# A change to a kernel

A Trainium2 kernel in raw Bass. Each change is traced through the code before it is run; then its result is given, and at the end why.

## The inputs

From the reference program:

~~~python
kernel_name = 'mk_adaln_d1_jaxref_r4_1663d6'
~~~

The reference program's inputs, by name, type and shape:

~~~text
L0_attn_hidden_states: float32 [2, 2048, 512]
L0_attn_in_proj_w: float32 [2048, 512]
L0_attn_conv_w: float32 [1024, 1, 4]
L0_attn_conv_b: float32 [1024]
L0_attn_x_proj_w: float32 [160, 1024]
L0_attn_dt_proj_w: float32 [1024, 128]
L0_attn_dt_proj_b: float32 [1024]
L0_attn_A_log: float32 [1024, 16]
L0_attn_D: float32 [1024]
L0_attn_out_proj_w: float32 [512, 1024]
L0_ffn_factors: float32 [8, 512, 512]
L0_ffn_bias: float32 [512]
L0_c: float32 [2, 512]
L0_wmod: float32 [512, 3072]
~~~

## The kernel

This version passes the check below. Parts that the changes do not touch are left out, as marked.

~~~python
from contextlib import ExitStack
import itertools
import math
import concourse.bass as bass
from concourse import mybir
F32 = mybir.dt.float32
ALU = mybir.AluOpType
ACT = mybir.ActivationFunctionType
P = 128
BATCH, SEQ, DIM = 2, 2048, 512
E, N, TAPS, RANK_DT = 1024, 16, 4, 128
RANK = 8
EPS = 1e-5
ROWS = 256
LB = ROWS // P
CHUNKS = BATCH * SEQ // ROWS
KD = DIM // P
KE = E // P
PAIRS = KE // 2
UNITS = N * PAIRS
STEPS = UNITS // 2
BANKS = 3
QUAD = 4
QUADS = UNITS // QUAD
# ... lines 25 to 30 stand in the diff
M_AT = (2, 2)
IN_AT = ((2, 3, 4, 5, 7, 8, 9, 10), (1, 3, 4, 5, 8, 9, 10, 11))
TAP_AT = ({5: 0, 7: 1, 10: 2, 12: 3}, {5: 0, 7: 1, 11: 2, 13: 3})
ADD_AT = ({6: 0, 8: 1, 11: 2, 13: 3}, {6: 0, 8: 1, 12: 2, 14: 3})
SILU_AT = ({7: 0, 9: 1, 12: 2, 14: 3}, {8: 0, 10: 1, 14: 2, 16: 3})
P_RING = 8
U_PAIRS = 3
H_TILES, Z_TILES = 3, 3
DT_PAIRS = 5
EVERY_POOL = (2, 2, 1, 1, 2, 2, 1, 2, 2, 2, 2, 1, 2, 2, 1, 1)
FIRST_POOL = (2, 2, 1, 1, 2, 1, 1, 1, 1, 1, 1, 1, 1, 1, 1, 1)
FOLD_POOL = (2, 2, 1, 1, 1, 1, 2, 1, 2, 2, 2, 1, 2, 2, 1, 1)
PER = CHUNKS // BATCH
POOLED = FIRST_POOL + FOLD_POOL + EVERY_POOL * (CHUNKS - 2)
FINAL = CHUNKS - 1
CONV_B, DT_B, SKIP, A_AT = TAPS, TAPS + 1, TAPS + 2, TAPS + 3
CHAN = A_AT + N
SA, CA, SB, CB = range(4)
# ... lines 49 to 51 left out
A_JOBS, A_FREES, C_JOBS = (6, 6), 4, 7
# ... lines 53 to 56 left out
def wait(eng, sem, value):
    if value > 0:
        eng.wait_ge(sem, value)
# ... lines 60 to 69 left out
def on_pool(quad):
    return range(POOLED[quad]) if closes_pair(quad) else range(QUAD - POOLED[quad], QUAD)
def on_dve(unit):
    quad, i = quad_of(unit)
    return i not in on_pool(quad)
def ends_pool(unit):
    quad, i = quad_of(unit)
# ... lines 77 to 94 left out
def carries_after(unit):
    return CARRIED_COUNT[unit]
# ... lines 97 to 101 left out
def slot_table():
    slots, slot = [], 0
    for k in POOLED:
        if slot + k > P_RING:
            slot = 0
        slots.append(slot)
        slot += k
    return slots
FIRST_SLOT = slot_table()
def slots_of(quad):
    return range(FIRST_SLOT[quad], FIRST_SLOT[quad] + POOLED[quad])
def turned_before(quad):
    before = quad - 1
    while before >= 0 and set(slots_of(quad)).isdisjoint(slots_of(before)):
        before -= 1
    return before + 1
def build(nc, x, win_m, xp_t, dt_t, wo_t, chan, cond_t, wmod, factors, bias, out):
    x_rows = x.rearrange("b (n t p) d -> b n p t d", t=LB, p=P)
    out_rows = out.rearrange("b (n t p) d -> b n p t d", t=LB, p=P)
    xp_v = xp_t.rearrange("(k p) r -> p k r", p=P)
    wo_v = wo_t.rearrange("(k p) d -> p k d", p=P)
    wmod_v = wmod.rearrange("(k p) (j d) -> j p k d", p=P, j=MODS)
# ... lines 124 to 128 left out
    with ExitStack() as ctx:
        def sb(name, shape):
            return ctx.enter_context(nc.sbuf_tensor(name, shape, F32))
        def bank(name):
            return ctx.enter_context(nc.psum_tensor(name, [P, 512], F32))
        def sem(name):
            return ctx.enter_context(nc.semaphore(name))
        win_h = [sb(f"win_h{i}", [P, KD, P]) for i in range(H_TILES)]
        win_z = [sb(f"win_z{i}", [P, KD, P]) for i in range(Z_TILES)]
# ... lines 138 to 140 left out
        ffn = sb("ffn", [P, KD, DIM])
        ident = sb("ident", [P, P])
# ... lines 143 to 146 left out
        mods = sb("mods", [P, 4, KD, BATCH])
        cond = sb("cond", [P, KD, BATCH])
        cond_s = sb("cond_s", [P, KD, BATCH])
        cond_h = sb("cond_h", [P, KD, BATCH])
        small = sb("small", [P, 3, LB])
        bias_in = sb("bias_in", [P, KD])
        bias_col = sb("bias_col", [P, KD, BATCH])
        xa = sb("xa", [P, LB, DIM])
        hT = [sb(f"hT{i}", [P, KD, ROWS]) for i in range(H_RING)]
# ... lines 156 to 158 left out
        hist = [sb(f"hist{i}", [P, KE, TAPS - 1]) for i in range(BATCH)]
        tanh_s = sb("tanh_s", [P, 512])
        hc = sb("hc", [P, KE, ROWS])
        dtr = tanh_s[:, 0:ROWS]
        bc_s = tanh_s[0:2 * N, ROWS:2 * ROWS]
# ... lines 164 to 166 left out
        dt = sb("dt", [P, DT_PAIRS, 2, ROWS])
        u = sb("u", [P, U_PAIRS, 2, ROWS])
        b_all = sb("b_all", [P, N, ROWS])
        c_all = sb("c_all", [P, N, ROWS])
        ub = sb("ub", [P, UB_RING, QUAD, 2, ROWS])
        state_p = sb("state_p", [P, P_RING, 2, ROWS])
        sc_d = sb("sc_d", [P, D_RING, 2, ROWS])
        skipped = sb("skipped", [P, 2, 2, ROWS])
        carry = sb("carry", [P, N, KE])
        seam = sb("seam", [P, N, KE])
        column = sb("column", [P, N, KE])
        y_rows = sb("y_rows", [P, LB, E])
        xc = sb("xc", [P, LB, DIM])
        yg = sb("yg", [P, KE, ROWS])
        z2 = pre_z[:, 0:LB * DIM].rearrange("p (t d) -> p t d", t=LB)
        stat_c = sb("stat_c", [P, LB, 6])
# ... lines 183 to 191 stand in the diff
        cond_all = xc[:, :, :].rearrange("p t d -> p (t d)").rearrange("p (k b q) -> p k b q", k=KD, b=BATCH)
        decay = [bank(f"decay{i}") for i in range(BANKS)]
        y_bank = bank("y_bank")
        bank_a = [bank(f"bank_a{i}") for i in range(2)]
        bank_c = [bank(f"bank_c{i}") for i in range(2)]
        ub_made, decay_made, scanned = sem("ub_made"), sem("decay_made"), sem("scanned")
        turned_d, turned_p = sem("turned_d"), sem("turned_p")
        multiplied, pooled, carried = sem("multiplied"), sem("pooled"), sem("carried")
        skip_turned, y_copied = sem("skip_turned"), sem("y_copied")
        ub_seamed, seam_decay, seam_made, marked = sem("ub_seamed"), sem("seam_decay"), sem("seam_made"), sem("marked")
        seam_added, column_made = sem("seam_added"), sem("column_made")
        a_full = [sem(f"a_full{i}") for i in range(2)]
        a_free = [sem(f"a_free{i}") for i in range(2)]
        c_full = [sem(f"c_full{i}") for i in range(2)]
        c_free = [sem(f"c_free{i}") for i in range(2)]
        xa_loaded, bn_a, stats_a, norm_a, z_a = sem("xa_loaded"), sem("bn_a"), sem("stats_a"), sem("norm_a"), sem("z_a")
        pre_made, tap_done, tapped, diag_made, tanh_h_made, skip_made = sem("pre_made"), sem("tap_done"), sem("tapped"), sem("diag_made"), sem("tanh_h_made"), sem("skip_made")
        pair_read = sem("pair_read")
        dt_made, u_made = sem("dt_made"), sem("u_made")
        h_loaded = [sem(f"h_loaded{i}") for i in range(H_TILES)]
        z_loaded = [sem(f"z_loaded{i}") for i in range(Z_TILES)]
        h_used, z_used = sem("h_used"), sem("z_used")
        bc_stored, h_copied = sem("bc_stored"), sem("h_copied")
        b_loaded = [sem(f"b_loaded{i}") for i in range(2)]
        c_loaded = [sem(f"c_loaded{i}") for i in range(2)]
        fac_added = sem("fac_added")
        ffn_loaded, bias_loaded, ffn_stored = sem("ffn_loaded"), sem("bias_loaded"), sem("ffn_stored")
        wo_scaled, ffn_scaled = sem("wo_scaled"), sem("ffn_scaled")
        wo_kept, wo_stored, ffn_kept, gate_turned = sem("wo_kept"), sem("wo_stored"), sem("ffn_kept"), sem("gate_turned")
        xc_loaded, bn_c, stats_c, norm_c, z_c = sem("xc_loaded"), sem("bn_c"), sem("stats_c"), sem("norm_c"), sem("z_c")
        tanh_g_made, out_stored = sem("tanh_g_made"), sem("out_stored")
        small_loaded, xp_loaded, wo_loaded = sem("small_loaded"), sem("xp_loaded"), sem("wo_loaded")
# ... lines 224 to 230 stand in the diff
        mods_made, rows_abs, rows_sign, rows_made, ident_set = sem("mods_made"), sem("rows_abs"), sem("rows_sign"), sem("rows_made"), sem("ident_set")
        a_jobs, a_frees, c_jobs = A_JOBS[0] * CHUNKS, A_FREES * CHUNKS, C_JOBS * (CHUNKS - 1)
# ... lines 233 to 238 stand in the diff
            if pairs == 1:
                eng.wait_ge(u_first, 1)
            else:
                wait(eng, u_made, pairs - 1)
# ... lines 243 to 246 left out
        def _(sp):
            def load_stage(j):
                if j >= 2:
                    sp.wait_ge(stage_used[j % 2], j // 2)
                sp.dma_start(staged[j % 2], wmod_v[STAGED[j]]).then_inc(stage_loaded[j % 2], 16)
            def store_bc(c, par):
                sp.wait_ge(a_free[1], A_FREES * c + 4)
                sp.dma_start(bc_dram[par].rearrange("i (n r) -> (i n) r", n=N), bc_s[:, :]).then_inc(bc_stored, 16)
            def load_b(c, par, h):
                if c:
                    sp.wait_ge(ub_made, QUADS * c - 2 * (1 - h) - 1)
                    wait(sp, column_made, SEAM_COLUMNS * seam_count(c - 1))
                sp.wait_ge(bc_stored, 16 * c + 16)
                n0 = h * N // 2
                src = bc_dram[par, 0:1, n0 * ROWS:(n0 + N // 2) * ROWS].to_broadcast([P, N * ROWS // 2])
                sp.dma_start(b_all[:, n0:n0 + N // 2, :].rearrange("p n r -> p (n r)"), src).then_inc(b_loaded[h], 16)
            def load_c(c, par, h):
                if c:
                    sp.wait_ge(multiplied, products_after(UNITS * c - (1 if h else N // 2 + 1)))
                    sp.wait_ge(pooled, QUADS * c - 2 * (1 - h))
# ... lines 267 to 269 left out
                sp.dma_start(c_all[:, n0:n0 + N // 2, :].rearrange("p n r -> p (n r)"), src).then_inc(c_loaded[h], 16)
# ... lines 271 to 400 left out
            for t in range(LB):
                sp.wait_ge(c_free[t], c_jobs + 2)
                sp.dma_start(rows_of(out_rows, FINAL)[:, t, :], xc[:, t, :]).then_inc(out_stored, 16)
# ... lines 404 to 406 left out
        def _(pool):
            pool.memset(ident[:, :], 1.0).then_inc(ident_set, 1)
            pool.wait_ge(ident_set, 1)
            pool.affine_select(out=ident[:, :], in_=ident[:, :], compare_op=ALU.is_equal, fill=0.0, base=0,
                               pattern=[[-1, P]], channel_multiplier=1).then_inc(consts_made, 1)
# ... lines 412 to 416 left out
            last.then_inc(consts_made, 1)
            pool.wait_ge(ident_set, 2)
            def deviations(c, mv, nrm, done, normed, used):
                pool.wait_ge(done, c + 1)
                wait(pool, used, c)
# ... lines 422 to 428 left out
            def make_u(c, q):
                pair, k = PAIRS * c + q, slice(2 * q, 2 * q + 2)
                pool.wait_ge(dt_made, pair + 1)
                pool.tensor_tensor(u[:, pair % U_PAIRS, :, :], dt[:, pair % DT_PAIRS, :, :], hc[:, k, :], ALU.mult).then_inc(u_made, 1)
            def carry_seam(c, half):
                es = slice(KE // 2 * half, KE // 2 * (half + 1))
                pool.wait_ge(seam_decay, 2 * seam_count(c) - 1 + half)
                pool.wait_ge(carried, carries_after(UNITS * (c - 1) + N * es.stop // 2 - 1))
                part = carry[:, :, es]
                pool.tensor_tensor(part, part, seam[:, :, es], ALU.mult).then_inc(seam_made, 1)
            def add_column(c, qs, columns, ns=slice(0, N)):
# ... lines 440 to 442 left out
                part = carry[:, ns, es]
                pool.tensor_tensor(part, part, column[:, ns, es], ALU.add).then_inc(seam_added, 1)
            def make_ub(quad):
                c, g = quad // QUADS, quad % QUADS
                q, n, slot = QUAD * g // N, QUAD * g % N, quad % UB_RING
                if n == 0 or quad == 1:
                    wait_u(pool, PAIRS * c + q + 1)
                if quad == N // QUAD:
# ... lines 451 to 453 left out
                wait(pool, scanned, QUAD * (quad - UB_RING + 1))
                pool.tensor_tensor(ub[:, slot, :, :, :],
                                   u[:, (PAIRS * c + q) % U_PAIRS, :, :].unsqueeze(1).to_broadcast([P, QUAD, 2, ROWS]),
                                   b_all[:, n:n + QUAD, :].unsqueeze(2).to_broadcast([P, QUAD, 2, ROWS]),
                                   ALU.mult).then_inc(ub_made, 1)
            def multiply_c(quad):
                c, g = quad // QUADS, quad % QUADS
                n = QUAD * g % N
                if quad == 0:
                    pool.wait_ge(c_first, 16)
                elif g < N // QUAD:
                    pool.wait_ge(c_loaded[2 * n // N], 16 * c + 16)
                last = QUAD * quad + on_pool(quad)[-1]
                pool.wait_ge(scanned, last + 1)
                pool.wait_ge(carried, carries_after(last))
                k, slot, n = POOLED[quad], FIRST_SLOT[quad], n + on_pool(quad)[0]
                part = state_p[:, slot:slot + k, :, :]
                pool.tensor_tensor(part, part, c_all[:, n:n + k, :].unsqueeze(2).to_broadcast([P, k, 2, ROWS]),
                                   ALU.mult).then_inc(pooled, 1)
            def add_factor(r):
                pool.wait_ge(ffn_loaded, 16)
                wait(pool, fac_added, 16 * (r - 1))
                pool.dma_start(ffn[:, :, :], fac_v[r], accum_op=ALU.add).then_inc(fac_added, 16)
            def keep_wo(i):
                if i == 0:
                    pool.wait_ge(wo_loaded, 16)
                    pool.wait_ge(rows_made, BATCH)
                wait(pool, wo_stored, 16 * i)
                pool.tensor_tensor(spare[2], wo[:, 2 * i:2 * i + 2, :], ga[:, 1:2, :].to_broadcast([P, 2, DIM]),
                                   ALU.mult).then_inc(wo_kept, 1)
            def scale_wo(i):
                pool.wait_ge(wo_kept, i + 1)
                part = wo[:, 2 * i:2 * i + 2, :]
                pool.tensor_tensor(part, part, ga[:, 0:1, :].to_broadcast([P, 2, DIM]), ALU.mult).then_inc(wo_scaled, 1)
            def keep_ffn(i):
                if i == 0:
                    pool.wait_ge(fac_added, 16 * (RANK - 1))
                    pool.wait_ge(rows_made, 2 * BATCH)
                    pool.wait_ge(c_full[1], 2)
                wait(pool, ffn_stored, 16 * i)
                pool.tensor_tensor(spare[0], ffn[:, 2 * i:2 * i + 2, :], gb[:, 1:2, :].to_broadcast([P, 2, DIM]),
                                   ALU.mult).then_inc(ffn_kept, 1)
            def scale_ffn(i):
                pool.wait_ge(ffn_kept, i + 1)
                part = ffn[:, 2 * i:2 * i + 2, :]
                pool.tensor_tensor(part, part, gb[:, 0:1, :].to_broadcast([P, 2, DIM]), ALU.mult).then_inc(ffn_scaled, 1)
            def make_diagonals():
                pool.wait_ge(prep, 3)
                pool.wait_ge(consts_made, 1)
                for i, k in enumerate(PE_TAPS):
                    pool.tensor_tensor(tap_diag[:, i, :, :], ident[:, :].unsqueeze(1).to_broadcast([P, KE, P]),
                                       conv[:, :, k:k + 1].to_broadcast([P, KE, P]), ALU.mult).then_inc(diag_made, 1)
# ... lines 506 to 558 left out
        def _(act):
            def keep_carry(unit):
# ... lines 561 to 573 left out
                act.activation(dst, src, ACT.Copy).then_inc(carried, 1)
            def decays(unit):
# ... lines 576 to 579 left out
                if unit >= BANKS:
                    before = freed_as[unit - BANKS]
                    keep_carry(before)
                    if on_dve(before):
                        act.wait_ge(carried, carries_after(before))
# ... lines 585 to 606 left out
            def modulate_before(c, j):
                act.wait_ge(a_full[j], A_JOBS[j] * c + 1)
                if c >= H_RING:
                    act.wait_ge(c_full[0], C_JOBS * (c - H_RING + 1))
                    act.wait_ge(c_full[1], C_JOBS * (c - H_RING + 1))
                modulate(bank_a[j], hT[c % H_RING], j, c // PER, SA, CA).then_inc(a_free[j], 1)
            def copy_h(c, q):
# ... lines 614 to 630 left out
                for j in range(2):
                    e = 2 * q + j
                    last = act.activation(h[:, j, :], h[:, j, :], ACT.Identity,
                                          bias=conv[:, e, TAPS:TAPS + 1], scale=conv[:, e, TAPS - 1:TAPS])
                last.then_inc(pre_made, 1)
            def tanh_before(c, q):
                if c:
                    act.wait_ge(tapped, PAIRS * (c - 1) + q + 1)
                else:
# ... lines 640 to 648 stand in the diff
                wait(act, skip_turned, pair - 1)
                for j in range(2):
                    e = 2 * q + j
                    last = act.activation(skipped[:, q % 2, j, :], hc[:, e, :], ACT.Identity, scale=ch[:, e, SKIP:SKIP + 1])
                last.then_inc(skip_made, 1)
            def copy_y(pair):
                c, q = pair // PAIRS, pair % PAIRS
                act.wait_ge(turned_p, N // QUAD * (pair + 1))
                act.wait_ge(turned_d, products_after(N * (pair + 1) - 1))
                if pair == 0:
                    act.wait_ge(stage_used[0], len(STAGED) // 2)
# ... lines 660 to 663 left out
                act.activation(y_rows[:, :, 2 * q * P:2 * (q + 1) * P], y_bank[:, :].rearrange("p (t e) -> p t e", t=LB),
                               ACT.Copy).then_inc(y_copied, 1)
            def copy_dt(c):
                act.wait_ge(a_full[0], A_JOBS[0] * c + 4)
                act.activation(dtr[:, :], bank_a[0][:, 0:ROWS], ACT.Copy).then_inc(a_free[0], 1)
            def copy_bc(c):
                act.wait_ge(a_full[1], A_JOBS[1] * c + 4)
                wait(act, bc_stored, 16 * c)
                act.activation(bc_s[:, :], bank_a[1][0:2 * N, 0:ROWS], ACT.Copy).then_inc(a_free[1], 1)
            def soft_dt(c, q):
                pair = PAIRS * c + q
                act.wait_ge(a_full[q % 2], A_JOBS[q % 2] * c + 5 + q // 2)
                wait_u(act, pair - DT_PAIRS + 1)
                wait(act, decay_made, N * (pair - DT_PAIRS + 1))
                for j in range(2):
                    e, src = 2 * q + j, bank_a[q % 2][:, j * ROWS:(j + 1) * ROWS]
                    last = act.activation(dt[:, pair % DT_PAIRS, j, :], src, ACT.Softplus, bias=ch[:, e, DT_B:DT_B + 1])
                last.then_inc(dt_made, 1)
            def add_seam(quad):
# ... lines 683 to 686 left out
                act.activation(ub[:, quad % UB_RING, :, :, 0], carry[:, n:n + QUAD, 2 * q:2 * q + 2], ACT.Copy).then_inc(ub_seamed, 1)
            def make_column(c, q, ns=slice(0, N)):
# ... lines 689 to 692 left out
                wait(act, seam_added, SEAM_ADDS * (seam_count(c) - 1))
                for j in range(2):
                    last = act.activation(column[:, ns, 2 * q + j], b_all[:, ns, 0], ACT.Identity,
                                          scale=u[:, pair % U_PAIRS, j, 0:1])
                last.then_inc(column_made, 1)
            def seam_decays(c, half):
                act.wait_ge(dt_made, PAIRS * c + 2 * half + 2)
                wait(act, seam_made, 2 * seam_count(c - 1) - 1 + half if seam_count(c - 1) else 0)
                for e in range(KE // 2 * half, KE // 2 * (half + 1)):
                    slot = (PAIRS * c + e // 2) % DT_PAIRS
                    last = act.activation(seam[:, :, e], decay_rate[:, e, :], ACT.Exp, scale=dt[:, slot, e % 2, 0:1])
                last.then_inc(seam_decay, 1)
            def tanh_gate(c, q):
# ... lines 706 to 712 left out
                act.activation(tanh_s[:, :], bank_c[q % 2][:, :], ACT.Tanh, scale=0.5).then_inc(tanh_g_made, 1)
            def tanh_gate_last(q):
                act.wait_ge(a_full[q % 2], a_jobs + q // 2 + 1)
                if q == 0:
                    act.wait_ge(bc_stored, 16 * CHUNKS)
                    act.wait_ge(a_full[1], a_jobs)
                    act.wait_ge(c_free[1], C_JOBS * (FINAL - 1) + 2)
                else:
                    act.wait_ge(a_free[(q - 1) % 2], a_frees + (q - 1) // 2 + 1)
                act.activation(tanh_s[:, :], bank_a[q % 2][:, :], ACT.Tanh, scale=0.5).then_inc(tanh_g_made, 1)
# ... lines 723 to 726 left out
            def modulate_after(c, j):
# ... lines 728 to 732 left out
                modulate(bank_c[j], hT[c % H_RING], j, c // PER, SB, CB).then_inc(c_free[j], 1)
            def rows_absolute(i, factor):
                for b in range(BATCH):
                    act.wait_ge(rows_sign, BATCH * i + b + 1)
                    act.activation(bank_c[b][:, :], bank_c[b][:, :], ACT.Abs, scale=2.0 * factor).then_inc(rows_abs, 1)
            act.wait_ge(small_loaded, 32)
            act.activation(decay_rate[:, :, :], ch[:, :, A_AT:], ACT.Exp).then_inc(rate_exp, 1)
            act.activation(cond_s[:, :, :], cond[:, :, :], ACT.Tanh, scale=0.5).then_inc(cond_tanh, 1)
            z_before(0)
            act.wait_ge(consts_made, 2)
# ... lines 743 to 746 left out
            for q in range(1, PAIRS):
                copy_h(0, q)
# ... lines 749 to 758 stand in the diff
                for s in range(STEPS):
                    a = s - H_LATE if c == 0 else s
# ... lines 761 to 767 left out
                    if la is not None:
                        if a == M_AT[c > 0]:
                            modulate_before(c + 1, 0)
                        if s == 21:
                            copy_dt(c + 1)
                        if s in (25, 29):
                            soft_dt(c + 1, 2 * (s // 29))
                            soft_dt(c + 1, 2 * (s // 29) + 1)
                    if lc is not None and s == 24:
                        modulate_after(c - 1, 1)
# ... lines 778 to 783 stand in the diff
                    if s in MARK_AT and (s != 30 or la is not None):
                        mark_starts(PAIRS * (c + s // 30) + MARK_AT[s])
# ... lines 786 to 832 left out
            for t in range(LB):
                act.wait_ge(shift_l, t + 1)
                act.activation(z2[:, t, :], xc[:, t, :], ACT.Identity,
                               bias=nrm_c[:, 1, t:t + 1], scale=nrm_c[:, 0, t:t + 1]).then_inc(z_l, 1)
# ... lines 837 to 846 stand in the diff
                pe.wait_ge(skip_made, pair + 1)
                wait(pe, y_copied, pair)
                for j in range(2):
                    for t in range(LB):
                        at = (2 * t + j) * P
                        last = pe.matmul(y_bank[:, at:at + P], skipped[:, pair % 2, j, t * P:(t + 1) * P], ident[:, :],
                                         start=(j == 0 and t == 0), stop=False, is_transpose=True, skip_group_check=True)
                last.then_inc(skip_turned, 1)
            def turn_state(tile, last_of_pair):
                for j in range(2):
                    for t in range(LB):
                        at = (2 * t + j) * P
                        last = pe.matmul(y_bank[:, at:at + P], tile[:, j, t * P:(t + 1) * P], ident[:, :],
                                         start=False, stop=last_of_pair, is_transpose=True, skip_group_check=True)
                return last
            def turn_on_dve(unit):
                if on_dve(unit):
                    i = products_after(unit)
                    pe.wait_ge(multiplied, i)
                    turn_state(sc_d[:, (i - 1) % D_RING, :, :], unit % N == N - 1).then_inc(turned_d, 1)
            def turn_on_pool(quad):
                pe.wait_ge(pooled, quad + 1)
                k, slot = POOLED[quad], FIRST_SLOT[quad]
                for i in range(k):
                    last = turn_state(state_p[:, slot + i, :, :], False)
                last.then_inc(turned_p, 1)
            def turn_closing(step):
                quad = step // 2
                if step % 2 == 0 and quad >= 2 and not closes_pair(quad - 2):
                    turn_on_pool(quad - 2)
# ... lines 877 to 879 left out
            def turn_states(step):
                quad = step // 2
                first = quad % (N // QUAD) == 0
                if step % 2 and first:
                    turn_skip(quad // (N // QUAD))
# ... lines 885 to 889 left out
            def turn_x(c, j):
                pe.wait_ge(z_a, c + 1)
                wait(pe, a_free[j], A_FREES * c)
                wait(pe, dt_made, PAIRS * c)
# ... lines 894 to 914 left out
            def project_h(c, q, j):
                if j == 0 and c == 0 and q >= 2:
                    pe.wait_ge(mods_made, 2)
                elif j == 0:
                    pe.wait_ge(a_free[q % 2], A_FREES * c + 1 + q // 2)
                    if q == 0:
                        pe.wait_ge(a_free[1], A_FREES * c + 1)
# ... lines 922 to 927 left out
            def project_dt(c, q):
                if c == 0:
                    pe.wait_ge(a_free[q % 2], A_FREES * c + 2 + q // 2)
                elif q == 0:
                    pe.wait_ge(a_free[0], A_FREES * c + 3)
                    pe.wait_ge(a_free[1], A_FREES * c + 2)
                elif q == PAIRS - 1:
                    pe.wait_ge(a_free[1], A_FREES * c + 3)
                for k in (2 * q, 2 * q + 1):
                    last = pe.matmul(bank_a[0][:, 0:ROWS], xp[:, k, 0:RANK_DT], hc[:, k, :], start=(k == 0), stop=(k == KE - 1))
                if q == PAIRS - 1:
                    last.then_inc(a_full[0], 1)
            def project_b_c(c, q):
                if c == 0 and q >= 2:
                    pe.wait_ge(a_free[q % 2], A_FREES * c + 2 + q // 2)
                for k in (2 * q, 2 * q + 1):
                    last = pe.matmul(bank_a[1][0:2 * N, 0:ROWS], xp[:, k, RANK_DT:], hc[:, k, :],
                                     start=(k == 0), stop=(k == KE - 1))
                if q == PAIRS - 1:
                    last.then_inc(a_full[1], 1)
            def expand_dt(c, q):
                pe.wait_ge(a_free[q % 2], A_FREES * c + 4)
                if q >= 2:
                    pe.wait_ge(dt_made, PAIRS * c + q - 1)
                for j in range(2):
                    m = 2 * q + j
                    last = pe.matmul(bank_a[q % 2][:, j * ROWS:(j + 1) * ROWS], dtw[:, m * P:(m + 1) * P], dtr[:, :],
                                     start=True, stop=True)
                last.then_inc(a_full[q % 2], 1)
# ... lines 957 to 1000 left out
            def turn_gate():
                pe.wait_ge(rows_made, 2 * BATCH)
# ... lines 1003 to 1022 left out
            def project_gate_last(q, j):
                if j == 0 and q < 2:
                    pe.wait_ge(a_free[q], a_frees)
                    pe.wait_ge(dt_made, PAIRS * CHUNKS)
                elif j == 0:
                    pe.wait_ge(a_free[q % 2], a_frees + 1)
                i = KE * FINAL + 2 * q + j
                pe.wait_ge(z_loaded[i % Z_TILES], 16 * (i // Z_TILES + 1))
                made = project_in(bank_a[q % 2], win_z[i % Z_TILES], hT[FINAL % H_RING], j)
                made.then_inc(a_full[q % 2] if j else z_used, 1)
            def turn_sums_last(q):
                pe.wait_ge(y_copied, PAIRS * FINAL + q + 1)
                pe.wait_ge(a_free[q % 2], a_frees + 2 + q // 2)
                for j in range(2):
                    for t in range(LB):
                        m = 2 * q + j
                        made = pe.transpose(bank_a[q % 2][:, j * ROWS + t * P:j * ROWS + (t + 1) * P],
                                            y_rows[:, t, m * P:(m + 1) * P], ident[:, :])
                made.then_inc(a_full[q % 2], 1)
            def project_out_last(t, q):
                if q == 0:
                    pe.wait_ge(c_free[t], c_jobs)
                pe.wait_ge(a_free[q % 2], a_frees + 3 + q // 2)
                for k in (2 * q, 2 * q + 1):
                    made = pe.matmul(bank_c[t][:, :], yg[:, k, t * P:(t + 1) * P], wo[:, k, :],
                                     start=(k == 0), stop=(k == KE - 1))
                made.then_inc(c_full[t] if q == PAIRS - 1 else sums_out, 1)
            def turn_z_last(t):
                pe.wait_ge(z_l, t + 1)
                pe.wait_ge(a_free[t], a_frees + 4)
# ... lines 1053 to 1058 stand in the diff
                for j in range(2):
                    n = 2 * i + j
# ... lines 1061 to 1081 stand in the diff
                    pe.wait_ge(prep, 4)
                    pe.wait_ge(mods_made, b + 3)
                else:
                    pe.wait_ge(rows_made, b + 1)
                for k in range(KD):
                    last = pe.matmul(bank_c[b][:, :], cond_all[:, k, b, :], staged[j % 2][:, k, :],
# ... lines 1088 to 1120 stand in the diff
                    if la is not None and a in ADD_AT[c > 0]:
                        add_tap(c + 1, ADD_AT[c > 0][a])
                    turn_closing(STEPS * c + s)
# ... lines 1124 to 1128 left out
                    if la is not None and c and s == 9:
                        project_h(c + 1, 2, 1)
                    if la is not None and s == 17:
# ... lines 1132 to 1140 stand in the diff
                        if s == 16:
                            turn_gate()
                        if s == 26:
                            pe.wait_ge(bias_scaled, 1)
                    if la is not None:
# ... lines 1146 to 1151 left out
                        if s == 16:
                            project_dt(c + 1, 0)
                        if s == 18:
                            project_dt(c + 1, 2)
                        if s == 18:
                            project_dt(c + 1, 3)
                        if s == 18:
                            project_b_c(c + 1, 0)
                        if s == 19:
                            project_b_c(c + 1, 1)
# ... lines 1162 to 1221 left out
            project_out_last(0, 2)
            turn_sums_last(3)
# ... lines 1224 to 1236 stand in the diff
        @block.vector
        def _(dve):
            def scan(unit):
# ... lines 1240 to 1242 left out
                if unit < QUAD:
# ... lines 1244 to 1247 left out
                    dve.wait_ge(ub_made, quad)
                if on_dve(unit):
                    dst = bk[:, :]
                else:
                    if i == on_pool(quad)[0]:
                        wait(dve, turned_p, turned_before(quad))
                    dst = state_p[:, FIRST_SLOT[quad] + i - on_pool(quad)[0], :, :].rearrange("p j r -> p (j r)")
                dve.tensor_tensor_scan(dst, bk[:, :],
                                       ub[:, quad % UB_RING, i, :, :].rearrange("p j r -> p (j r)"),
                                       0.0, ALU.mult, ALU.add).then_inc(scanned, 1)
            def multiply_c(unit):
# ... lines 1259 to 1261 left out
                if unit < QUAD:
# ... lines 1263 to 1265 left out
                wait(dve, turned_d, i - D_RING + 1)
                dve.wait_ge(scanned, unit + 1)
                dve.tensor_tensor(sc_d[:, i % D_RING, :, :], bk[:, :].rearrange("p (j r) -> p j r", j=2),
                                  c_all[:, n:n + 1, :].to_broadcast([P, 2, ROWS]), ALU.mult).then_inc(multiplied, 1)
            def stats(c, src, stat, bn, used):
                wait(dve, used, c)
# ... lines 1272 to 1274 left out
            def means(c, stat, mv, bn, done, normed):
                dve.wait_ge(bn, c + 1)
                wait(dve, normed, NORMS * c)
# ... lines 1278 to 1288 left out
            def taps(c, q):
                bk = h_lane(c, q)
                dve.wait_ge(pre_made, PAIRS * c + q + 1)
                for k in range(dve_taps(c)):
                    for j in range(2):
                        e, part = 2 * q + j, bk[:, j * ROWS:(j + 1) * ROWS]
                        if k:
                            dve.wait_ge(tap_done, tap_start(c, q) + 2 * (k - 1) + j + 1)
                        dve.scalar_tensor_tensor(out=part, in0=pre[q % 2][:, j, k:k + ROWS], scalar=conv[:, e, k:k + 1],
                                                 in1=part, op0=ALU.mult, op1=ALU.add).then_inc(tap_done, 1)
            def silu_before(c, q):
# ... lines 1300 to 1306 stand in the diff
                if q == 0 and c:
                    dve.wait_ge(c_full[1], C_JOBS * (c - 1) + 5)
                dve.wait_ge(tanh_g_made, PAIRS * c + q + 1)
                dve.scalar_tensor_tensor(out=yg[:, 2 * q:2 * q + 2, :].rearrange("p k r -> p (k r)"), in0=tanh_s[:, :],
                                         scalar=1.0, in1=bank_c[q % 2][:, :], op0=ALU.add,
                                         op1=ALU.mult).then_inc(c_free[q % 2], 1)
            def silu_gate_last(q):
                if q == 0:
                    dve.wait_ge(c_full[1], C_JOBS * (FINAL - 1) + 5)
                dve.wait_ge(tanh_g_made, PAIRS * FINAL + q + 1)
                dve.scalar_tensor_tensor(out=yg[:, 2 * q:2 * q + 2, :].rearrange("p k r -> p (k r)"), in0=tanh_s[:, :],
                                         scalar=1.0, in1=bank_a[q % 2][:, :], op0=ALU.add,
                                         op1=ALU.mult).then_inc(a_free[q % 2], 1)
            def gate_sums_last(q):
                dve.wait_ge(a_full[q % 2], a_jobs + 3 + q // 2)
                part = yg[:, 2 * q:2 * q + 2, :].rearrange("p k r -> p (k r)")
                dve.tensor_tensor(part, bank_a[q % 2][:, :], part, ALU.mult).then_inc(a_free[q % 2], 1)
            def gate_sums(c, q):
                dve.wait_ge(c_full[q % 2], C_JOBS * c + 3 + q // 2)
                part = yg[:, 2 * q:2 * q + 2, :].rearrange("p k r -> p (k r)")
                dve.tensor_tensor(part, bank_c[q % 2][:, :], part, ALU.mult).then_inc(c_free[q % 2], 1)
            def residual_mixer(c, t):
# ... lines 1329 to 1331 left out
                dve.tensor_tensor(xc[:, t, :], bank_c[t][:, :], xc[:, t, :], ALU.add).then_inc(c_free[t], 1)
# ... lines 1333 to 1336 left out
            def add_ffn(c, t):
                dve.wait_ge(c_full[t], C_JOBS * c + 7)
                dve.tensor_tensor(xc[:, t, :], bank_c[t][:, :], xc[:, t, :], ALU.add).then_inc(c_free[t], 1)
            def scale_bias():
                dve.wait_ge(bias_loaded, 16)
                dve.wait_ge(gate_turned, 1)
                dve.scalar_tensor_tensor(out=bias_col[:, :, :], in0=bank_c[0][:, 0:KD * BATCH].rearrange("p (k b) -> p k b", b=BATCH),
# ... lines 1344 to 1356 stand in the diff
                    dve.tensor_scalar(gates[:, b, :], bank_c[b][:, :], 0.0, -0.5, ALU.is_ge, ALU.add).then_inc(rows_sign, 1)
            def clamp_rows(i, gates, factor):
                for b in range(BATCH):
                    dve.wait_ge(rows_abs, BATCH * i + b + 1)
                    dve.scalar_tensor_tensor(out=gates[:, b, :], in0=bank_c[b][:, :], scalar=0.5 * factor, in1=gates[:, b, :],
                                             op0=ALU.max, op1=ALU.mult).then_inc(rows_made, 1)
            def make_first_u():
                dve.wait_ge(dt_made, 1)
                dve.tensor_tensor(u[:, 0, :, :], dt[:, 0, :, :], hc[:, 0:2, :], ALU.mult).then_inc(u_first, 1)
            def make_first_ub(n):
                dve.wait_ge(u_first, 1)
                dve.wait_ge(b_spread, n // 2 + 1)
                b_row = bank_c[n // 2][:, n % 2 * ROWS:(n % 2 + 1) * ROWS]
                dve.tensor_tensor(ub[:, 0, n, :, :], u[:, 0, :, :], b_row.unsqueeze(1).to_broadcast([P, 2, ROWS]),
# ... lines 1371 to 1375 left out
            dve.tensor_scalar(cond_h[:, :, :], cond_s[:, :, :], 0.5, None, ALU.mult).then_inc(prep, 1)
            dve.tensor_scalar(conv[:, :, :], ch[:, :, 0:TAPS + 1], 0.5, None, ALU.mult).then_inc(prep, 1)
# ... lines 1378 to 1385 stand in the diff
            dve.tensor_copy(cond_all, cond_h[:, :, :].unsqueeze(3).to_broadcast([P, KD, BATCH, P])).then_inc(prep, 1)
            dve.wait_ge(rate_exp, 1)
# ... lines 1388 to 1395 left out
            for n in range(QUAD):
                make_first_ub(n)
            def one_round(c, par, la, lc):
                for s in range(STEPS):
# ... lines 1400 to 1418 left out
                    scan(unit + 1)
                    multiply_c(unit)
# ... lines 1421 to 1429 stand in the diff
                            sign_rows(s // 11, (ga, gb)[s // 11])
                        if s in (8, 13):
# ... lines 1432 to 1460 left out
            for t in range(LB):
# ... lines 1462 to 1464 left out
                dve.tensor_tensor(xc[:, t, :], bank_c[t][:, :], xc[:, t, :], ALU.add).then_inc(c_free[t], 1)
                dve.wait_ge(c_free[t], c_jobs + 1)
                if t == 0:
                    dve.wait_ge(stats_c, FINAL)
                dve.bn_stats(stat_c[:, t, :], xc[:, t, :]).then_inc(bn_c, 1)
                dve.wait_ge(bn_c, FINAL + 1 + t)
                if t == 0:
                    dve.wait_ge(norm_c, NORMS * FINAL)
# ... lines 1473 to 1477 left out
            for t in range(LB):
                dve.wait_ge(c_full[t], c_jobs + 2)
                dve.tensor_tensor(xc[:, t, :], bank_c[t][:, :], xc[:, t, :], ALU.add).then_inc(c_free[t], 1)
# ... lines 1481 to 1501 left out
~~~

## The check

Each version is built for the chip and then run in the instruction-level simulator with its race detector on. The run must end, and the outputs must be finite and agree with the reference within bounds. A version can fail by a data race, a semaphore race, a deadlock, NaN or inf, wrong values, a read of memory that it has not written, or a refusal by the build. The simulator fills memory that was never written with NaN and refuses most reads of bytes that still belong to an earlier tile.

## Change 1, to the kernel above

~~~diff
--- before.py
+++ after.py
@@ -25,6 +25,7 @@
 UB_RING = 3
 D_RING = 4
 DVE_TAPS = 1
+WARM, WARM_H, WARM_L = 12, 2, 8
 PE_TAPS = range(DVE_TAPS, TAPS - 1)
 H_RING = 3
 H_LATE = 3
@@ -183,9 +184,7 @@
         mv_c = sb("mv_c", [P, LB, 2])
         nrm_c = sb("nrm_c", [P, 2, LB])
         warm = sb("warm", [P, 1])
-        mod_row = [hc[0:BATCH, 2 * j:2 * j + 2, :].rearrange("p k r -> p (k r)") for j in range(2)]
         spare = [hT[i][:, :, :].rearrange("p k r -> p (k r)").rearrange("p (t d) -> p t d", t=2) for i in range(H_RING)]
-        mod_row += [spare[2][0:BATCH, j, :] for j in range(2)]
         staged = [y_rows[:, :, :].rearrange("p t e -> p (t e)").rearrange("p (k d) -> p k d", k=KD),
                   yg[:, :, :].rearrange("p k r -> p (k r)").rearrange("p (k d) -> p k d", k=KD)]
         ga, gb = y_rows[:, :, DIM:2 * DIM], xc[:, :, :]
@@ -224,7 +223,7 @@
         stage_loaded = [sem(f"stage_loaded{i}") for i in range(2)]
         stage_used = [sem(f"stage_used{i}") for i in range(2)]
         consts_made, rate_exp, cond_tanh, prep = sem("consts_made"), sem("rate_exp"), sem("cond_tanh"), sem("prep")
-        bias_scaled, mods_copied, mods_turned = sem("bias_scaled"), sem("mods_copied"), sem("mods_turned")
+        bias_scaled = sem("bias_scaled")
         b_spread, b_first, c_first = sem("b_spread"), sem("b_first"), sem("c_first")
         u_first, ub_first = sem("u_first"), sem("ub_first")
         sums_out, norm_l, shift_l, z_l, h2_made = sem("sums_out"), sem("norm_l"), sem("shift_l"), sem("z_l"), sem("h2_made")
@@ -233,6 +232,8 @@
         block = ctx.enter_context(nc.Block())
         def h_lane(c, q):
             return bank_c[q % 2] if c == 0 and q >= 2 else bank_a[q % 2]
+        def tanh_lane(c, q):
+            return skipped[:, 0, :, :].rearrange("p j r -> p (j r)") if c == 0 and q % 2 else tanh_s[:, :]
         def rows_of(view, c):
             return view[c // PER, c % PER]
         def wait_u(eng, pairs):
@@ -640,9 +641,10 @@
                     act.wait_ge(tap_done, tap_start(0, q) + 2 * (TAPS - 1))
                 if q == 0 and (c >= 2):
                     act.wait_ge(c_free[1], C_JOBS * (c - 2) + 2)
-                if q:
-                    act.wait_ge(a_free[(q - 1) % 2], A_FREES * c + 2 + (q - 1) // 2)
-                act.activation(tanh_s[:, :], h_lane(c, q)[:, :], ACT.Tanh).then_inc(tanh_h_made, 1)
+                if q >= (2 if c == 0 else 1):
+                    before = q - 2 if c == 0 else q - 1
+                    act.wait_ge(a_free[before % 2], A_FREES * c + 2 + before // 2)
+                act.activation(tanh_lane(c, q), h_lane(c, q)[:, :], ACT.Tanh).then_inc(tanh_h_made, 1)
             def skip(c, q):
                 pair = PAIRS * c + q
                 act.wait_ge(a_free[q % 2], A_FREES * c + 2 + q // 2)
@@ -749,10 +751,9 @@
                 tanh_before(0, q - 1)
             tanh_before(0, PAIRS - 1)
             act.activation(warm[:, :], ident[:, 0:1], ACT.Softplus)
+            copy_dt(0)
             copy_bc(0)
-            copy_dt(0)
             soft_dt(0, 0)
-            soft_dt(0, 1)
             act.wait_ge(prep, 5)
             mark_starts(0)
             def one_round(c, par, la, lc):
@@ -778,6 +779,7 @@
                     if c == 0 and s == 1:
                         skip(0, 0)
                     if c == 0 and s == 2:
+                        soft_dt(0, 1)
                         soft_dt(0, 2)
                         soft_dt(0, 3)
                     decays(2 * step + 1)
@@ -837,10 +839,9 @@
             for t in range(LB):
                 act.wait_ge(a_full[t], a_jobs + 5)
                 for k in range(KD):
-                    made = act.activation(hT[(FINAL + 1) % H_RING][:, k, t * P:(t + 1) * P], bank_a[t][:, k * P:(k + 1) * P], ACT.Identity,
+                    act.activation(hT[(FINAL + 1) % H_RING][:, k, t * P:(t + 1) * P], bank_a[t][:, k * P:(k + 1) * P], ACT.Identity,
                                           bias=mods[:, SB, k, BATCH - 1:BATCH],
-                                          scale=mods[:, CB, k, BATCH - 1:BATCH])
-                made.then_inc(h2_made, 1)
+                                          scale=mods[:, CB, k, BATCH - 1:BATCH]).then_inc(h2_made, 1)
         @block.tensor
         def _(pe):
             def turn_skip(pair):
@@ -1053,6 +1054,9 @@
                 for k in range(KD):
                     made = pe.transpose(bank_a[t][:, k * P:(k + 1) * P], z2[:, t, k * P:(k + 1) * P], ident[:, :])
                 made.then_inc(a_full[t], 1)
+            def warm_up(times):
+                for _ in range(times):
+                    pe.matmul(y_bank[:, 0:P], ident[:, :], ident[:, :], start=True, stop=True)
             def spread_b(i):
                 if i == 0:
                     pe.wait_ge(a_free[1], 4)
@@ -1061,21 +1065,16 @@
                     last = pe.matmul(bank_c[i][:, j * ROWS:(j + 1) * ROWS], ident[0:2 * N, n:n + 1].to_broadcast([2 * N, P]),
                                      bc_s[:, :], start=True, stop=True)
                 last.then_inc(b_spread, 1)
-            def row_mods(j):
+            def column_mods(j):
                 i = j % 2
                 pe.wait_ge(stage_loaded[i], 16 * (j // 2 + 1))
                 if j >= 2:
                     pe.wait_ge(ub_first, 2 * i + 2)
-                for k in range(KD):
-                    last = pe.matmul(bank_c[i][0:BATCH, :], cond_h[:, k, :], staged[i][:, k, :],
-                                     start=(k == 0), stop=(k == KD - 1))
+                for m in range(KD):
+                    for k in range(KD):
+                        last = pe.matmul(bank_c[i][:, m * BATCH:(m + 1) * BATCH], staged[i][:, k, m * P:(m + 1) * P], cond_h[:, k, :],
+                                         start=(k == 0), stop=(k == KD - 1))
                 last.then_inc(stage_used[i], 1)
-            def turn_mods(i):
-                pe.wait_ge(mods_copied, i + 1)
-                for m in range(KD):
-                    last = pe.matmul(bank_c[i % 2][:, m * BATCH:(m + 1) * BATCH], mod_row[i][:, m * P:(m + 1) * P],
-                                     ident[0:BATCH, 0:BATCH], start=True, stop=True)
-                last.then_inc(mods_turned, 1)
             def mod_rows(j, b):
                 pe.wait_ge(stage_loaded[j % 2], 16 * (j // 2 + 1))
                 if j == 4:
@@ -1088,33 +1087,33 @@
                                      start=(k == 0), stop=(k == KD - 1))
                 if b == BATCH - 1:
                     last.then_inc(stage_used[j % 2], 1)
+            pe.wait_ge(consts_made, 1)
+            warm_up(WARM)
             pe.wait_ge(prep, 2)
-            row_mods(0)
+            column_mods(0)
             pe.wait_ge(consts_made, 2)
             turn_x(0, 0)
             turn_x(0, 1)
-            row_mods(1)
-            turn_mods(0)
-            turn_mods(1)
+            column_mods(1)
+            warm_up(WARM_H)
             for q in range(PAIRS):
                 project_h(0, q, 0)
                 project_h(0, q, 1)
             pe.wait_ge(xp_loaded, 32)
-            project_dt(0, 0)
-            project_dt(0, 1)
-            project_b_c(0, 0)
-            project_b_c(0, 1)
-            for q in range(2, PAIRS):
+            for q in range(2):
+                project_dt(0, q)
                 project_b_c(0, q)
-                project_dt(0, q)
+            project_dt(0, 2)
+            project_dt(0, 3)
+            project_b_c(0, 2)
+            expand_dt(0, 0)
+            project_b_c(0, 3)
             spread_b(0)
-            expand_dt(0, 0)
+            spread_b(1)
             expand_dt(0, 1)
-            spread_b(1)
             expand_dt(0, 2)
-            expand_dt(0, 3)
-            row_mods(2)
-            row_mods(3)
+            column_mods(2)
+            column_mods(3)
             def one_round(c, par, la, lc):
                 for s in range(STEPS):
                     a = s - H_LATE if c == 0 else s
@@ -1132,9 +1131,8 @@
                         project_dt(c + 1, 1)
                     turn_states(STEPS * c + s)
                     if c == 0:
-                        if s == 2:
-                            turn_mods(2)
-                            turn_mods(3)
+                        if s == 1:
+                            expand_dt(0, 3)
                         if s in (4, 9):
                             mod_rows(4 + s // 9, 0)
                             mod_rows(4 + s // 9, 1)
@@ -1224,13 +1222,14 @@
             project_out_last(1, 2)
             project_out_last(0, 3)
             project_out_last(1, 3)
+            warm_up(WARM_L)
             for t in range(LB):
                 pe.wait_ge(c_free[t], c_jobs + 1)
                 spread_bias(t, BATCH - 1)
                 turn_z_last(t)
             for t in range(LB):
-                pe.wait_ge(h2_made, t + 1)
                 for k in range(KD):
+                    pe.wait_ge(h2_made, KD * t + k + 1)
                     made = pe.matmul(bank_c[t][:, :], hT[(FINAL + 1) % H_RING][:, k, t * P:(t + 1) * P], ffn[:, k, :],
                                      start=False, stop=(k == KD - 1), skip_group_check=True)
                 made.then_inc(c_full[t], 1)
@@ -1300,7 +1299,7 @@
                 dve.wait_ge(tanh_h_made, PAIRS * c + q + 1)
                 wait(dve, skip_made, PAIRS * (c - 1) + q + 1)
                 wait_u(dve, PAIRS * (c - 1) + q + 1)
-                dve.scalar_tensor_tensor(out=hc[:, 2 * q:2 * q + 2, :].rearrange("p k r -> p (k r)"), in0=tanh_s[:, :],
+                dve.scalar_tensor_tensor(out=hc[:, 2 * q:2 * q + 2, :].rearrange("p k r -> p (k r)"), in0=tanh_lane(c, q),
                                          scalar=1.0, in1=h_lane(c, q)[:, :], op0=ALU.add,
                                          op1=ALU.mult).then_inc(a_free[q % 2], 1)
             def silu_gate(c, q):
@@ -1344,13 +1343,10 @@
                                          scalar=math.sqrt(RANK), in1=bias_in[:, :].unsqueeze(2).to_broadcast([P, KD, BATCH]),
                                          op0=ALU.mult, op1=ALU.mult).then_inc(bias_scaled, 1)
             def copy_mods(i, kind):
-                dve.wait_ge(mods_turned, i + 1)
+                dve.wait_ge(stage_used[i % 2], i // 2 + 1)
                 dst = mods[:, kind, :, :].rearrange("p k b -> p (k b)")
                 one = 1.0 if kind in (CA, CB) else 0.0
                 dve.tensor_scalar(dst, bank_c[i % 2][:, 0:KD * BATCH], one, None, ALU.add).then_inc(mods_made, 1)
-            def copy_mod_rows(i):
-                dve.wait_ge(stage_used[i % 2], i // 2 + 1)
-                dve.tensor_copy(mod_row[i], bank_c[i % 2][0:BATCH, :]).then_inc(mods_copied, 1)
             def sign_rows(i, gates):
                 for b in range(BATCH):
                     dve.wait_ge(stage_used[i], 3)
@@ -1378,8 +1374,6 @@
             stats_before(0)
             means(0, stat_a, mv_a, bn_a, stats_a, norm_a)
             shifts(0, mv_a, nrm_a, norm_a)
-            copy_mod_rows(0)
-            copy_mod_rows(1)
             copy_mods(0, SA)
             copy_mods(1, CA)
             dve.wait_ge(prep, 2)
@@ -1421,9 +1415,6 @@
                     multiply_c(unit + 1)
                     if c == 0:
                         if s == 1:
-                            copy_mod_rows(2)
-                            copy_mod_rows(3)
-                        if s == 3:
                             copy_mods(2, SB)
                             copy_mods(3, CB)
                         if s in (6, 11):
~~~

### Trace

1. Hunks in diff order.
- Constants `WARM, WARM_H, WARM_L = 12, 2, 8` are added.
- `mod_row`, views of hc and spare[2], is removed.
- Semaphores mods_copied and mods_turned are removed.
- `tanh_lane` is added: skipped[:, 0] when c is 0 and q is odd, else tanh_s.
- `tanh_before` writes tanh_lane and has new a_free waits.
- ACT runs copy_dt(0) before copy_bc(0). soft_dt(0, 1) moves to round 0, s == 2.
- h2_made is now incremented once per k.
- PE gains `warm_up`, which writes y_bank[:, 0:128].
- `row_mods` and `turn_mods` become `column_mods`, writing bank_c[i] columns 0 to 7.
- The PE prologue is reordered: project_dt, project_b_c, expand_dt and spread_b. expand_dt(0, 3) moves to s == 1.
- The final FFN waits on h2_made per k.
- `silu_before` reads tanh_lane.
- `copy_mods` waits on stage_used, `copy_mod_rows` is gone, and DVE's copy_mods(2) and copy_mods(3) move from s == 3 to s == 1.

2. Is tanh_lane safe? The chunk 0 a_free values are as follows. modulate_before brings each to 1. silu(0,0) makes a_free[0]=2 and silu(0,1) makes a_free[1]=2. silu(0,2) and silu(0,3) make them 3, and copy_dt and copy_bc make them 4, matching `A_FREES` = 4. tanh_before(0,2) overwrites tanh_s, last read by silu(0,0), and waits a_free[0] >= 2. tanh_before(0,3) overwrites skipped[:, 0], last read by silu(0,1), and waits a_free[1] >= 2. For c >= 1 the wait is the old one with before = q-1. These hold.

3. Does skip(0, 0) at s == 1 overwrite skipped[:, 0] while silu(0,3) reads it? Its own wait, a_free[0] >= 2, does not cover that. ACT has earlier passed copy_bc(0), though, which waits `a_full[1]` >= 4. That value comes from project_b_c(0,3), which waited a_free[1] >= 2 + 3//2 = 3, that is silu(0,3). The transitive order covers it.

4. copy_dt(0) writes tanh_s[:, 0:256], read by silu(0,2). It waits a_full[0] >= 4, signalled by project_dt(0,3). PE had passed project_dt(0,2) with a_free[0] >= 3, that is silu(0,2). copy_bc comes later on the same chain. Neither overwrites a live tanh.

5. column_mods operands: the stationary operand is staged[i][:, k, m*128:(m+1)*128], 128 by 128, and the moving operand is cond_h[:, k, :], 128 by 2. The output is 128 by 2 at column 2m, up to column 7. Each m group starts and finishes before the next, so the later start's clearing of the bank's bits (the Trainium skill's PSUM page says bits, not data) harms no open sum. copy_mods reads [:, 0:8] in (m b) order, which matches "p k b". stage_used[i] is incremented by the last matmul, and copy_mods waits i//2+1: 1, 1, 2, 2. project_h(0,2) into bank_c[0] waits mods_made >= 2. column_mods(2) waits ub_first >= 2 and column_mods(3) waits >= 4, after the readers of the spread banks. mod_rows(4, b) waits mods_made >= b+3, which fits.

6. Now the reordered PE prologue. The new issue order is project_dt(0,0), project_b_c(0,0), project_dt(0,1), project_b_c(0,1), and so on. Banks: project_dt writes bank_a[0][:, 0:256]; project_b_c writes `bank_a[1][0:2 * N, 0:ROWS]`. In chunk 0, h_lane(0,0) is bank_a[0] and h_lane(0,1) is bank_a[1].

7. Who is still using bank_a[1] when project_b_c(0,0) runs? tanh_before(0,1) reads it on ACT, and silu_before(0,1) reads it on DVE through `in1=h_lane(c, q)[:, :]`. The increment saying that these are done is a_free[1] reaching 2, from silu_before(0,1).

8. Which PE wait covers that value? project_dt(0,0) has `pe.wait_ge(a_free[q % 2], A_FREES * c + 2 + q // 2)`, here a_free[0] >= 2, which is silu(0,0). project_b_c(0,0) has only `if c == 0 and q >= 2:`, so nothing at q = 0. The wait a_free[1] >= 2 is in project_dt(0,1), now issued after project_b_c(0,0). In the old text both project_dt(0,0) and project_dt(0,1) stood ahead of project_b_c(0,0), so that wait was already passed.

9. Could an earlier PE wait imply it? project_h(0,1) waits a_free[1] >= 1, the modulate. project_h(0,2) and project_h(0,3) at j == 0 wait mods_made >= 2, set by copy_mods before the taps. `pe.wait_ge(xp_loaded, 32)` is a load. Lines 922 to 927 of project_h are left out; a bank_c projection has no evident need for silu(0,1), and the explicit per-pair waits in project_dt indicate that it is not ordered there. warm_up has no wait. The a_free[0] >= 2 from silu(0,0) cannot stand for silu(0,1): ACT's loop makes the tanhs in q order, and tanh(0,0) precedes tanh(0,1). DVE lines 1388 to 1395 are unseen, but the silus' natural order is the same.

10. So matmuls k = 0, 1 of project_b_c(0,0) write partitions 0 to 31, columns 0 to 255 of bank_a[1] with start at k = 0, unordered with the ACT tanh and the DVE silu of pair 1. That is a PE write against readers in one bank and quadrant. The PSUM page calls simultaneous access there a collision, and overwritten values would also damage hc[:, 2, :].

11. The remaining prologue. project_b_c(0,1) follows project_dt(0,1), hence after a_free[1] >= 2. project_dt(0,2) and project_dt(0,3) bring a_free[0] >= 3 and a_free[1] >= 3. expand_dt(0,0) waits a_free[0] >= 4 from copy_dt, which is now first on ACT, so PE does not need copy_bc before issuing project_b_c(0,3): no cycle. spread_b(0) waits a_free[1] >= 4. expand_dt(0,2) waits dt_made >= 1, met by soft_dt(0,0) in the prologue. expand_dt(0,3) at s == 1 waits dt_made >= 2, from soft_dt(0,1) at ACT s == 2. ACT's first steps use pair 0 only, and DVE's D_RING of 4 leaves slack for the early products, so no cycle appears in the printed lines.

12. warm_up: the first use waits consts_made >= 1 after ident's affine_select; y_bank is unused by others then. WARM_L follows turn_sums_last(3), whose wait y_copied >= PAIRS*FINAL+4 covers the last reader of y_bank. h2_made rises 8 times, and the waits 4t+k+1 run 1 to 8. Both are consistent.

13. Weighing: most of the change is well ordered, but the first project_b_c has lost its guard on bank_a[1]. The missing order exists on every schedule, and a happens-before detector should report it in the prologue, before any wrong output could be compared. The forecast is a data race in PSUM between PE's project_b_c(0,0) and pair 1's tanh or silu.

Verdict before the run: it fails with a data race (chance of passing: 4 in 100).

### Result

The version failed with a data race.

~~~text
PsumBankConflict: PSUM bank conflict (core 0): PE WRITE(bank_a1) and the earlier Activation READ(bank_a1) both use PSUM bank 5, partitions 0-31, and nothing orders them: the earlier instruction is Activation instruction #25 and engine PE is only synchronized with Activation instructions through #19.
Prior Instruction I-3088 : ACT Activation wait:S[tap_done]>=12 out=[dt.float32@skipped_set:[[1024, 128], [1, 512]]] in=[dt.float32@bank_a1_set:[[512, 128], [1, 512]], 0, 1, 0] func=ActivationFunctionType.Tanh  update:S[tanh_h_made]++1
Current Instruction I-11444 :  PE Matmult out=[dt.float32@bank_a1_set:[[512, 32], [1, 256]]] in=[dt.float32@hc_set:[[2048, 128], [1, 256]], dt.float32@xp_set+128:[[1280, 128], [1, 32]]] start_tensor_calc=True stop_tensor_calc=False tile_size=(128, 32) tile_position=(0, 0) 
~~~

## Trying a fix

Steps 7 to 10 found it: ACT instruction #25, I-3088, is pair 1's Tanh on `bank_a1`, while PE, I-11444, knows ACT only through #19. `project_b_c(0, 0)` needs `a_free[1]` at 2 before writing; a wait there keeps the new interleaving.

~~~diff
--- before.py
+++ after.py
@@ -940,4 +940,6 @@
                     last.then_inc(a_full[0], 1)
             def project_b_c(c, q):
+                if c == 0 and q == 0:
+                    pe.wait_ge(a_free[1], A_FREES * c + 2)
                 if c == 0 and q >= 2:
                     pe.wait_ge(a_free[q % 2], A_FREES * c + 2 + q // 2)
~~~

`silu_before(0, 1)` raises `a_free[1]` to 2 after pair 1's taps and Tanh, so the wait orders every use of the bank before the write. It needs nothing that PE issues later, and `project_dt(0, 1)` waits for the same value, so no new cycle or count arises. The main risk is a fault hidden behind this one, such as the moved `expand_dt(0, 3)` against left-out lines; the printed waits cover it. Chance of passing: 87 in 100.

The patched version passed the check.

The pass confirms that the added wait closes the reported conflict, and no second fault showed; the patched version was not run on a chip. It is a cure: it gives up only the forbidden overlap of `project_b_c(0, 0)` with pair 1's work on `bank_a[1]`. The wait in `project_dt(0, 1)` now repeats it. The forecast's "the printed waits cover it" is a guess where left-out lines are concerned.

## Why change 1 failed

The rule comes from the PSUM page: two engines may not use one bank and quadrant unordered. Before the change, `project_dt(0, 1)` stood ahead of `project_b_c(0, 0)`, and its wait guarded the later call's write as well.

A chip is exposed too: the PSUM page says such a collision raises an error and spoils reads, and even without overlap in time the early write replaces data still to be read. That damage was not run.

The trace in hindsight. The trace's forecast was right, and step 8 decided it. Step 9 left lines 922 to 927 open, and the message settles them for the tanh: nothing in them orders it before the write. The step's DVE order rested on left-out lines 1388 to 1395; the message names only the tanh read. Step 11's "slack" from `D_RING` was a guess. The patched version ran to the end, so the prologue and the moved `expand_dt(0, 3)` do not deadlock there, but the run does not show that `D_RING` is the reason.

To carry over. When calls are reordered on one engine, list the waits each call contains and check that every write still follows a wait that frees its memory, directly or through other waits, above all where a call skips its own wait and relied on a neighbour's.
